# A change to a kernel

A Trainium2 kernel in Tile. Each change is traced through the code before it is run; then its result is given, and at the end why.

## The kernel

This version passes the check below.

~~~python
from contextlib import ExitStack
import concourse.bass as bass
import concourse.tile as tile
from concourse import mybir
from concourse.masks import make_identity
from concourse._compat import with_exitstack
F32 = mybir.dt.float32
I32 = mybir.dt.int32
AF = mybir.ActivationFunctionType
ALU = mybir.AluOpType
AX = mybir.AxisListType
ET = mybir.EngineType
PSUM = bass.MemoryType.PSUM
EPS = 1e-5
HEADS = 16
DH = 64
BIG = 3.0e38
@with_exitstack
def kernel_body(
    ctx: ExitStack,
    tc: tile.TileContext,
    x: bass.AP,
    lat_ctx: bass.AP,
    g_xattn: bass.AP,
    g_ffn: bass.AP,
    ln_m_g: bass.AP,
    ln_m_b: bass.AP,
    ln_l_g: bass.AP,
    ln_l_b: bass.AP,
    wq: bass.AP,
    wkv: bass.AP,
    wout: bass.AP,
    gate_w: bass.AP,
    w1: bass.AP,
    b1: bass.AP,
    w2: bass.AP,
    b2: bass.AP,
    out: bass.AP,
):
    nc = tc.nc
    P = 128
    B, S, D = x.shape
    SC = lat_ctx.shape[1]
    INNER = wq.shape[1]
    E, _, FF = w1.shape
    KD = D // P
    NF = FF // P
    NP = HEADS // 2
    CC = 3
    CP = SC // CC
    NK = SC + S
    T = B * S
    CAP = T
    PADS = E * CAP
    NSLOT = 2 * T // P + E - 1
    C = D + 4
    RG = 4
    chunks = [(c * CP, CP) for c in range(CC)] + [(SC, S)]
    NCK = 4
    KC = (NK + NCK - 1) // NCK
    NKP = NCK * KC
    keys = [(c * KC, min(KC, NK - c * KC)) for c in range(NCK)]
    NG = NP // 2
    outf = out.rearrange("b s d -> (b s) d")
    const = ctx.enter_context(tc.tile_pool(name="const", bufs=1))
    dram = ctx.enter_context(tc.tile_pool(name="dram", bufs=1, space=bass.MemoryType.DRAM))
    acc = dram.tile([T + P, D], F32, name="acc")
    xg = dram.tile([E * CAP + P, C], F32, name="xg")
    b1d = dram.tile([E, P, NF], F32, name="b1d")
    ident = const.tile([P, P], F32, name="ident")
    make_identity(nc, ident)
    nhalf = const.tile([P, 4], F32, name="nhalf")
    nc.gpsimd.memset(nhalf, -0.5)
    rank = const.tile([P, E], F32, name="rank")
    for e in range(E):
        nc.gpsimd.memset(rank[:, e : e + 1], float(E - e))
    eoff = const.tile([P, E], F32, name="eoff")
    for e in range(E):
        nc.gpsimd.memset(eoff[:, e : e + 1], float(e * CAP))
    ones = const.tile([P, P], F32, name="ones")
    nc.gpsimd.memset(ones, 1.0)
    before = const.tile([P, P], F32, name="before")
    nc.gpsimd.memset(before, 1.0)
    nc.gpsimd.affine_select(
        out=before,
        in_=before,
        pattern=[[1, P]],
        compare_op=ALU.is_gt,
        fill=0.0,
        base=0,
        channel_multiplier=-1,
    )
    tok = const.tile([S, B], I32, name="tok")
    nc.gpsimd.iota(tok, pattern=[[S, B]], base=0, channel_multiplier=1)
    pad = const.tile([P, C], F32, name="pad")
    nc.gpsimd.memset(pad, 0.0)
    nc.gpsimd.iota(
        pad[:, D + 1 : D + 2].bitcast(I32), pattern=[[0, 1]], base=T, channel_multiplier=1
    )
    lg = const.tile([S, B, E], F32, name="lg")
    macc = const.tile([S, E], F32, name="macc")
    nc.gpsimd.memset(macc, 0.0)
    tg = const.tile([P, 2], F32, name="tg")
    nc.sync.dma_start(tg[:, 0:1], g_xattn.partition_broadcast(P))
    nc.sync.dma_start(tg[:, 1:2], g_ffn.partition_broadcast(P))
    nc.scalar.activation(tg, tg, AF.Tanh)
    lnrows = const.tile([4 * KD, P], F32, name="lnrows")
    for n, v in enumerate((ln_m_g, ln_m_b, ln_l_g, ln_l_b)):
        nc.sync.dma_start(lnrows[n * KD : (n + 1) * KD, :], v.rearrange("(k p) -> k p", p=P))
    b1rows = const.tile([E * NF, P], F32, name="b1rows")
    gw_sb = const.tile([P, KD, E], F32, name="gw_sb")
    lnT = const.tile([P, 4 * KD], F32, name="lnT")
    b1T = const.tile([P, E * NF], F32, name="b1T")
    def fill(n):
        q = CAP // P
        rows = xg[n * CAP : (n + 1) * CAP, :].rearrange("(q p) c -> p q c", p=P)
        nc.sync.dma_start(rows, pad.unsqueeze(1).to_broadcast([P, q, C]))
    with ExitStack() as at:
        wp = at.enter_context(tc.tile_pool(name="wattn", bufs=1))
        io = at.enter_context(tc.tile_pool(name="io", bufs=3))
        small = at.enter_context(tc.tile_pool(name="small", bufs=3))
        proj = at.enter_context(tc.tile_pool(name="proj", bufs=2))
        rows = at.enter_context(tc.tile_pool(name="rows", bufs=2))
        rt = at.enter_context(tc.tile_pool(name="rt", bufs=2))
        soft = at.enter_context(tc.tile_pool(name="soft", bufs=2))
        ps_m = at.enter_context(tc.tile_pool(name="ps_m", bufs=4, space=PSUM))
        ps_s = at.enter_context(tc.tile_pool(name="ps_s", bufs=2, space=PSUM))
        wq_sb = wp.tile([P, KD, INNER], F32, name="wq_sb")
        wkv_sb = wp.tile([P, KD, 2 * INNER], F32, name="wkv_sb")
        wo_sb = wp.tile([P, NP, D], F32, name="wo_sb")
        xin, cin = {}, {}
        kvT, qT, kT, vv = {}, {}, {}, {}
        outT, lat = {}, {}
        def load(b):
            xin[b] = io.tile([S, 1, D], F32, tag="xin", name=f"xin_{b}", bufs=6)
            nc.sync.dma_start(xin[b][:, 0, :], x[b])
            cin[b] = io.tile([CP, CC, D], F32, tag="cin", name=f"cin_{b}")
            nc.sync.dma_start(cin[b], lat_ctx[b].rearrange("(p c) d -> p c d", c=CC))
        def stat(st, mv, c, src):
            nc.vector.bn_stats(st[:, c, :], src)
            nc.vector.bn_aggr(mv[:, c, :], st[:, c, :])
        def ln_parts(b):
            st = small.tile([CP, CC + 1, 6], F32, tag="stc", name=f"stc_{b}")
            mv = small.tile([CP, CC + 1, 2], F32, tag="mvc", name=f"mvc_{b}")
            rs = small.tile([CP, CC + 2], F32, tag="rsc", name=f"rsc_{b}")
            def latents():
                stat(st[:S], mv[:S], CC, xin[b][:, 0, :])
                gp = nc.gpsimd
                ve = small.tile([CP, CC + 2], F32, tag="vec", name=f"vec_{b}")
                gp.tensor_scalar(ve[:, :CC], mv[:, :CC, 1], EPS, None, ALU.add)
                gp.tensor_tensor(rs[:, :CC], ve[:, :CC], nhalf[:CP, :CC], ALU.pow)
                v, r = mv[:S, CC, 1:2], rs[:S, CC : CC + 1]
                e1, e2 = ve[:S, CC : CC + 1], ve[:S, CC + 1 :]
                gp.tensor_scalar(e1, v, EPS, None, ALU.add)
                gp.tensor_tensor(r, e1, nhalf[:S, :1], ALU.pow)
                gp.tensor_tensor(e2, v, r, ALU.mult)
                gp.tensor_tensor(e2, e2, r, ALU.mult)
                gp.tensor_scalar(e2, e2, EPS, None, ALU.add)
                gp.tensor_tensor(e1, e2, nhalf[:S, :1], ALU.pow)
                gp.tensor_tensor(rs[:S, CC + 1 :], r, e1, ALU.mult)
            def apply(dst, src, rows, c, r):
                nc.vector.tensor_scalar(
                    dst, src, mv[:rows, c, 0:1], rs[:rows, r : r + 1], ALU.subtract, ALU.mult
                )
            def latents_apply():
                lat[b] = io.tile([S, 1, D], F32, tag="lat", name=f"lat_{b}", bufs=2)
                apply(lat[b][:, 0, :], xin[b][:, 0, :], S, CC, CC + 1)
            first = [lambda c=c: stat(st, mv, c, cin[b][:, c, :]) for c in range(CC)]
            then = [
                lambda c=c: apply(cin[b][:, c, :], cin[b][:, c, :], CP, c, c) for c in range(CC)
            ]
            return first + [latents], then + [latents_apply]
        def turn(b, k):
            if b % 2 == 0 and k == 0:
                kvT[b // 2] = proj.tile([P, KD, 2, NK], F32, tag="kvT", name=f"kvT_{b}")
            ps = ps_m.tile([P, 512], F32, tag="m", name=f"ps_turn_{b}_{k}")
            for c, (o, n) in enumerate(chunks):
                src = cin[b][:, c, :] if c < CC else lat[b][:, 0, :]
                nc.tensor.transpose(
                    ps[:, o : o + n], src[:, k * P : (k + 1) * P], ident[:n, :n]
                )
            dst = kvT[b // 2][:, k, b % 2, :]
            for lo, hi, v in ((0, SC, 0), (SC, NK, 2)):
                nc.scalar.activation(
                    dst[:, lo:hi],
                    ps[:, lo:hi],
                    AF.Identity,
                    bias=lnT[:, (v + 1) * KD + k : (v + 1) * KD + k + 1],
                    scale=lnT[:, v * KD + k : v * KD + k + 1],
                )
        def q_unit(g, i):
            if i == 0:
                qT[g] = proj.tile([P, NP, 2, S], F32, tag="qT", name=f"qT_{g}")
            ps = ps_m.tile([P, 2, S], F32, tag="m", name=f"ps_q_{g}_{i}")
            for k in range(KD):
                nc.tensor.matmul(
                    ps,
                    lhsT=wq_sb[:, k, i * P : (i + 1) * P],
                    rhs=kvT[g][:, k, :, SC:NK],
                    start=(k == 0),
                    stop=(k == KD - 1),
                )
            nc.scalar.mul(qT[g][:, i], ps, DH**-0.5)
        def k_unit(b, i):
            ps = ps_m.tile([P, 512], F32, tag="m", name=f"ps_k_{b}_{i}")
            for k in range(KD):
                nc.tensor.matmul(
                    ps[:, :NK],
                    lhsT=wkv_sb[:, k, i * P : (i + 1) * P],
                    rhs=kvT[b // 2][:, k, b % 2, :],
                    start=(k == 0),
                    stop=(k == KD - 1),
                )
            kT[b, i] = proj.tile([P, NK], F32, tag="kT", name=f"kT_{b}_{i}", bufs=9)
            nc.scalar.copy(kT[b, i], ps[:, :NK])
        def v_unit(b, h, c):
            if c == 0:
                vv[b, h] = proj.tile([KC, NCK, 512], F32, tag="vv", name=f"vv_{b}_{h}")
            o, n = keys[c]
            ps = ps_m.tile([P, 512], F32, tag="m", name=f"ps_v_{b}_{h}_{c}")
            for k in range(KD):
                nc.tensor.matmul(
                    ps[:n],
                    lhsT=kvT[b // 2][:, k, b % 2, o : o + n],
                    rhs=wkv_sb[:, k, INNER + h * 512 : INNER + (h + 1) * 512],
                    start=(k == 0),
                    stop=(k == KD - 1),
                )
            nc.scalar.copy(vv[b, h][:n, c, :], ps[:n])
        pss, nmx, ex, sm, exT = {}, {}, {}, {}, {}
        def scores(n):
            b, s = divmod(n, NG)
            for i in (2 * s, 2 * s + 1):
                ps = ps_s.tile([S, 2, 512], F32, tag="s", name=f"ps_s_{b}_{i}")
                for j in range(2):
                    r = slice(j * DH, (j + 1) * DH)
                    nc.tensor.matmul(
                        ps[:, j, :NK],
                        lhsT=qT[b // 2][r, i, b % 2, :],
                        rhs=kT[b, i][r, :],
                        start=True,
                        stop=True,
                    )
                pss[b, i] = ps
            for i in (2 * s, 2 * s + 1):
                nmx[b, i] = soft.tile([S, 2], F32, tag="nmx", name=f"nmx_{b}_{i}", bufs=4)
                nc.vector.tensor_reduce(
                    nmx[b, i], pss[b, i][:, :, :NK], AX.X, ALU.max, negate=True
                )
        def exps(n, p):
            b, s = divmod(n, NG)
            i = 2 * s + p
            ps = pss.pop((b, i))
            t = soft.tile([S, 2, NKP], F32, tag="ex", name=f"ex_{b}_{i}", bufs=4)
            nc.gpsimd.memset(t[:, :, NK:], 0.0)
            sm[b, i] = soft.tile([S, 2], F32, tag="sm", name=f"sm_{b}_{i}", bufs=4)
            for j in range(2):
                nc.scalar.activation(
                    t[:, j, :NK],
                    ps[:, j, :NK],
                    AF.Exp,
                    bias=nmx[b, i][:, j : j + 1],
                    accum_out=sm[b, i][:, j : j + 1],
                )
            ex[b, i] = t
        def norm(n, p):
            b, s = divmod(n, NG)
            i = 2 * s + p
            rc = soft.tile([S, 2], F32, tag="rc", name=f"rc_{b}_{i}", bufs=4)
            nc.vector.reciprocal(rc, sm.pop((b, i)))
            for j in range(2):
                nc.vector.tensor_scalar_mul(
                    ex[b, i][:, j, :NK], ex[b, i][:, j, :NK], rc[:, j : j + 1]
                )
        def turn_attn(n, h):
            b, s = divmod(n, NG)
            i, j = 2 * s + h // 2, h % 2
            ps = ps_m.tile([KC, NCK, S], F32, tag="m", name=f"ps_t_{b}_{i}_{j}")
            for c in range(NCK):
                nc.tensor.transpose(
                    ps[:, c, :], ex[b, i][:, j, c * KC : (c + 1) * KC], ident[:S, :S]
                )
            exT[b, i, j] = soft.tile([KC, NCK, S], F32, tag="exT", name=f"exT_{b}_{i}_{j}", bufs=6)
            nc.vector.tensor_copy(exT[b, i, j], ps)
        def attend(n):
            b, s = divmod(n, NG)
            if s == 0:
                outT[b] = soft.tile([P, NP, S], F32, tag="outT", name=f"outT_{b}")
            ps = ps_m.tile([P, 2, S], F32, tag="m", name=f"ps_o_{b}_{s}")
            for p in range(2):
                i = 2 * s + p
                for c, (_, m) in enumerate(keys):
                    for j in range(2):
                        h = 2 * i + j
                        nc.tensor.matmul(
                            ps[j * DH : (j + 1) * DH, p, :],
                            lhsT=vv[b, h // 8][:m, c, (h % 8) * DH : (h % 8 + 1) * DH],
                            rhs=exT[b, i, j][:m, c, :],
                            start=(c == 0),
                            stop=(c == NCK - 1),
                        )
            nc.scalar.copy(outT[b][:, 2 * s : 2 * s + 2, :], ps)
        xr, sel, topv = {}, {}, {}
        ps_p, rsx, mvx, x1, ps_xn, xT = {}, {}, {}, {}, {}, {}
        def project(b):
            g, j = divmod(b, RG)
            if j == 0:
                xr[g] = rows.tile([S, RG, 2, C], F32, tag="xr", name=f"xr_{g}")
                nc.gpsimd.memset(xr[g][:, :, :, D + 2 :], 0.0)
            ps_p[b] = ps_m.tile([S, D], F32, tag="m", name=f"ps_p_{b}")
            for i in range(NP):
                nc.tensor.matmul(
                    ps_p[b],
                    lhsT=outT[b][:, i, :],
                    rhs=wo_sb[:, i, :],
                    start=(i == 0),
                    stop=(i == NP - 1),
                )
        def residual(b):
            x1[b] = io.tile([S, D], F32, tag="x1", name=f"x1_{b}", bufs=2)
            nc.vector.scalar_tensor_tensor(
                x1[b], ps_p.pop(b), tg[:S, 0:1], xin[b][:, 0, :], ALU.mult, ALU.add
            )
            nc.sync.dma_start(acc[b * S : (b + 1) * S, :], x1[b])
            st = small.tile([S, 1, 6], F32, tag="stx", name=f"stx_{b}")
            mvx[b] = small.tile([S, 1, 2], F32, tag="mvx", name=f"mvx_{b}")
            stat(st, mvx[b], 0, x1[b])
            ve = small.tile([S, 1], F32, tag="vex", name=f"vex_{b}")
            nc.gpsimd.tensor_scalar(ve, mvx[b][:, 0, 1:2], EPS, None, ALU.add)
            rsx[b] = small.tile([S, 1], F32, tag="rsx", name=f"rsx_{b}")
            nc.gpsimd.tensor_tensor(rsx[b], ve, nhalf[:S, :1], ALU.pow)
        def normed(b):
            g, j = divmod(b, RG)
            nc.vector.tensor_scalar(
                xr[g][:, j, 0, :D], x1[b], mvx[b][:, 0, 0:1], rsx[b], ALU.subtract, ALU.mult
            )
            nc.gpsimd.tensor_copy(xr[g][:, j, 1, :D], xr[g][:, j, 0, :D])
        def turn_normed(b):
            g, j = divmod(b, RG)
            ps_xn[b] = ps_m.tile([P, KD, S], F32, tag="m", name=f"ps_xn_{b}")
            for k in range(KD):
                nc.tensor.transpose(
                    ps_xn[b][:, k, :], xr[g][:, j, 0, k * P : (k + 1) * P], ident[:S, :S]
                )
        def normed_out(b):
            xT[b] = io.tile([P, KD, S], F32, tag="xT", name=f"xT_{b}", bufs=2)
            nc.vector.tensor_copy(xT[b], ps_xn.pop(b))
        ps_lg = {}
        def logits_of(b):
            ps_lg[b] = ps_m.tile([S, E], F32, tag="m", name=f"ps_lg_{b}")
            for k in range(KD):
                nc.tensor.matmul(
                    ps_lg[b],
                    lhsT=xT[b][:, k, :],
                    rhs=gw_sb[:, k, :],
                    start=(k == 0),
                    stop=(k == KD - 1),
                )
        def logits_out(b):
            nc.vector.tensor_copy(lg[:, b, :], ps_lg.pop(b))
        def over_e(v):
            return v.unsqueeze(2).to_broadcast([S, RG, E])
        def over_b(v):
            return v.unsqueeze(1).to_broadcast([S, RG, E])
        def first_largest(src, n, g):
            mx = rt.tile([S, RG], F32, tag=f"mx{n}", name=f"mx{n}_{g}")
            nc.vector.tensor_reduce(mx, src, AX.X, ALU.max)
            at = rt.tile([S, RG, E], F32, tag=f"sel{n}", name=f"sel{n}_{g}")
            nc.vector.tensor_tensor(at, src, over_e(mx), ALU.is_equal)
            nc.vector.tensor_tensor(at, at, over_b(rank[:S]), ALU.mult)
            top = rt.tile([S, RG], F32, tag=f"top{n}", name=f"top{n}_{g}")
            nc.vector.tensor_reduce(top, at, AX.X, ALU.max)
            nc.vector.tensor_tensor(at, at, over_e(top), ALU.is_equal)
            return mx, at
        def route_parts(g):
            logits = lg[:, g * RG : (g + 1) * RG, :]
            v = {}
            def new(tag, shape, dtype=F32):
                v[tag] = rt.tile(shape, dtype, tag=tag, name=f"{tag}_{g}")
                return v[tag]
            def first_choice():
                v["m1"], v["s1"] = first_largest(logits, 1, g)
            def second_choice():
                rest = new("rest", [S, RG, E])
                nc.vector.scalar_tensor_tensor(rest, v["s1"], -BIG, logits, ALU.mult, ALU.add)
                v["m2"], v["s2"] = first_largest(rest, 2, g)
                p2 = new("p2", [S, RG])
                nc.vector.tensor_tensor(p2, v["m2"], v["m1"], ALU.subtract)
                nc.scalar.activation(p2, p2, AF.Exp)
            def counts():
                both = new("both", [S, RG, E])
                nc.vector.tensor_tensor(both, v["s1"], v["s2"], ALU.add)
                had = new("had", [S, RG, E])
                nc.vector.tensor_copy(had[:, 0, :], macc)
                for j in range(1, RG):
                    nc.vector.tensor_tensor(
                        had[:, j, :], had[:, j - 1, :], both[:, j - 1, :], ALU.add
                    )
                nc.vector.tensor_tensor(macc, had[:, RG - 1, :], both[:, RG - 1, :], ALU.add)
            def places():
                ps = ps_m.tile([S, RG, E], F32, tag="m", name=f"ps_pos_{g}")
                v["ps"] = ps
                nc.tensor.matmul(
                    ps, lhsT=before[:S, :S], rhs=v["both"], start=True, stop=False
                )
                nc.tensor.matmul(ps, lhsT=ones[:S, :S], rhs=v["had"], start=False, stop=True)
            def gates():
                den = new("den", [S, RG])
                nc.vector.tensor_scalar(den, v["p2"], 1.0, None, ALU.add)
                c1 = new("c1", [S, RG])
                nc.vector.reciprocal(c1, den)
                nc.vector.tensor_scalar(xr[g][:, :, 0, D], c1, tg[:S, 1:2], None, ALU.mult)
                nc.vector.tensor_tensor(
                    xr[g][:, :, 1, D], xr[g][:, :, 0, D], v["p2"], ALU.mult
                )
                for k in range(2):
                    nc.gpsimd.tensor_copy(
                        xr[g][:, :, k, D + 1].bitcast(I32), tok[:, g * RG : (g + 1) * RG]
                    )
            def slots_of():
                place = new("place", [S, RG, E])
                nc.vector.tensor_tensor(place, v["ps"], over_b(eoff[:S]), ALU.add)
                slot = new("slot", [S, 2, RG])
                for k, s in enumerate((v["s1"], v["s2"])):
                    nc.vector.tensor_tensor(s, s, place, ALU.mult)
                    nc.vector.tensor_reduce(slot[:, k, :], s, AX.X, ALU.add)
                sloti = new("sloti", [S, 2, RG], I32)
                nc.vector.tensor_copy(sloti, slot)
                for j in range(RG):
                    for k in range(2):
                        nc.gpsimd.indirect_dma_start(
                            out=xg[:, :],
                            out_offset=bass.IndirectOffsetOnAxis(
                                ap=sloti[:, k, j : j + 1], axis=0
                            ),
                            in_=xr[g][:, j, k, :],
                            in_offset=None,
                        )
            return first_choice, second_choice, counts, places, gates, slots_of
        load(0)
        nc.scalar.dma_start(wq_sb, wq.rearrange("(k p) f -> p k f", p=P))
        load(1)
        for v in range(2):
            nc.scalar.dma_start(
                wkv_sb[:, :, v * INNER : (v + 1) * INNER],
                wkv[:, v * INNER : (v + 1) * INNER].rearrange("(k p) f -> p k f", p=P),
            )
        load(2)
        nc.sync.dma_start(xg[PADS : PADS + P, :], pad)
        nc.sync.dma_start(wo_sb, wout.rearrange("(c p) d -> p c d", p=P))
        nc.sync.dma_start(b1rows, b1.rearrange("e (c p) -> (e c) p", p=P))
        nc.sync.dma_start(gw_sb, gate_w.rearrange("(k p) e -> p k e", p=P))
        ps = ps_m.tile([P, 4 * KD], F32, tag="m", name="ps_ln")
        nc.tensor.transpose(ps, lnrows, ident[: 4 * KD, : 4 * KD])
        nc.vector.tensor_copy(lnT, ps)
        def ln(b):
            for parts in ln_parts(b):
                for part in parts:
                    part()
        for b in range(2):
            ln(b)
            for k in range(KD):
                turn(b, k)
        for i in range(2):
            q_unit(0, i)
            k_unit(0, i)
        scores(0)
        exps(0, 0)
        for i in range(2, 4):
            q_unit(0, i)
            k_unit(0, i)
        exps(0, 1)
        ln(2)
        for c in range(NCK):
            v_unit(0, 0, c)
        norm(0, 0)
        norm(0, 1)
        load(3)
        for i in range(4, 6):
            q_unit(0, i)
        for k in range(KD):
            turn(2, k)
        ps = ps_m.tile([P, E * NF], F32, tag="m", name="ps_b1")
        nc.tensor.transpose(ps, b1rows, ident[: E * NF, : E * NF])
        nc.vector.tensor_copy(b1T, ps)
        nc.sync.dma_start(
            b1d.rearrange("e p c -> p e c"), b1T.rearrange("p (e c) -> p e c", e=E)
        )
        ln_now, ln_then = ln_parts(3)
        for part in ln_now + ln_then:
            part()
        LAST = B * NG
        order = ExitStack()
        order.enter_context(tc.manual_schedule(engines={ET.PE, ET.DVE, ET.Activation, ET.SP}))
        fills = {1: 3, 2: 3, 3: 2}
        filled = 0
        for n in range(LAST):
            b, s = divmod(n, NG)
            if s == 0:
                if b + 4 < B:
                    load(b + 4)
                for _ in range(fills.get(b, 0)):
                    fill(filled)
                    filled += 1
            kb, ks = divmod(n + 2, NG)
            ku = [lambda i=2 * ks + p: k_unit(kb, i) for p in range(2)] if kb < B else []
            if s < 2:
                vu = [lambda c=2 * s + p: v_unit(b, 1, c) for p in range(2)]
            elif b + 1 < B:
                vu = [lambda c=2 * (s - 2) + p: v_unit(b + 1, 0, c) for p in range(2)]
            else:
                vu = []
            g, i = divmod(n + 6, 2 * NG)
            qu = [lambda: q_unit(g, i)] if g < B // 2 else []
            pe = [[], [], [], [], []]
            dve = [[], [], [], []]
            if b % 2 == 1 and s in (1, 2) and b + 3 < B:
                if s == 1:
                    ln_now, ln_then = ln_parts(b + 3)
                for h in range(4):
                    dve[h].append(ln_now[h] if s == 1 else ln_then[h])
            if b % 2 == 1 and s == 3:
                if b + 3 < B:
                    pe[1] += [lambda k=k: turn(b + 3, k) for k in range(KD)]
                if b + 4 < B:
                    ln_now, ln_then = ln_parts(b + 4)
                    for h in range(4):
                        dve[h].append(ln_now[h])
            if b % 2 == 0 and b > 0 and s == 0 and b + 3 < B:
                for h in range(4):
                    dve[h].append(ln_then[h])
            if b % 2 == 0 and s == 1 and b + 3 < B:
                pe[1] += [lambda k=k: turn(b + 3, k) for k in range(KD)]
            if b > 0 and s == 0:
                pe[3].append(lambda: project(b - 1))
                dve[3].append(lambda: residual(b - 1))
            if b > 0 and s == 1:
                dve[0].append(lambda: normed(b - 1))
                pe[2].append(lambda: turn_normed(b - 1))
                dve[2].append(lambda: normed_out(b - 1))
                pe[4].append(lambda: logits_of(b - 1))
            if b > 0 and s == 2:
                dve[0].append(lambda: logits_out(b - 1))
                if b % RG == 0:
                    r = route_parts(b // RG - 1)
                    for h in range(3):
                        dve[h + 1].append(r[h])
            if b > 0 and s == 3 and b % RG == 0:
                pe[0].append(r[3])
                dve[0].append(r[4])
                dve[1].append(r[5])
            if n > 0:
                attend(n - 1)
            more = n + 1 < LAST
            if more:
                scores(n + 1)
                exps(n + 1, 0)
            slots = [vu[:1], qu, ku[:1], vu[1:], ku[1:]]
            for h in range(5):
                for unit in slots[h] + pe[h]:
                    unit()
                if h == 4:
                    break
                turn_attn(n, h)
                for part in dve[h]:
                    part()
                if more and h == 0:
                    exps(n + 1, 1)
                if more and h in (1, 3):
                    norm(n + 1, h // 2)
        attend(LAST - 1)
        order.close()
        b = B - 1
        for part in (project, residual, normed, turn_normed, normed_out, logits_of, logits_out):
            part(b)
        for part in route_parts(B // RG - 1):
            part()
    wpool = ctx.enter_context(tc.tile_pool(name="wexp", bufs=2))
    tiles = ctx.enter_context(tc.tile_pool(name="tiles", bufs=2))
    mp = ctx.enter_context(tc.tile_pool(name="map", bufs=1))
    ps_h = ctx.enter_context(tc.tile_pool(name="ps_h", bufs=4, space=PSUM))
    ps_y = ctx.enter_context(tc.tile_pool(name="ps_y", bufs=2, space=PSUM))
    ps_r = ctx.enter_context(tc.tile_pool(name="ps_r", bufs=2, space=PSUM))
    ps = ps_r.tile([P, E], F32, tag="r", name="ps_count")
    nc.tensor.matmul(ps, lhsT=ones[:S, :], rhs=macc, start=True, stop=True)
    whole = mp.tile([P, E], I32, name="whole")
    nc.vector.tensor_scalar(whole, ps, float(P - 1), None, ALU.add)
    nc.vector.tensor_single_scalar(whole, whole, -P, op=ALU.bitwise_and)
    size = mp.tile([P, E], F32, name="size")
    nc.vector.tensor_copy(size, whole)
    first = mp.tile([P, E + 1], F32, name="first")
    nc.vector.memset(first[:, 0:1], 0.0)
    for e in range(E):
        nc.vector.tensor_tensor(
            first[:, e + 1 : e + 2], first[:, e : e + 1], size[:, e : e + 1], ALU.add
        )
    row = mp.tile([P, 1], F32, name="row")
    nc.gpsimd.iota(
        row, pattern=[[0, 1]], base=0, channel_multiplier=P, allow_small_or_imprecise_dtypes=True
    )
    begun = mp.tile([P, E], F32, name="begun")
    nc.vector.tensor_scalar(begun, first[:, :E], row, None, ALU.is_le)
    where = mp.tile([P, 2], F32, name="where")
    nc.vector.tensor_reduce(where[:, 0:1], begun, AX.X, ALU.add)
    nc.vector.tensor_scalar(where[:, 0:1], where[:, 0:1], -1.0, None, ALU.add)
    nc.vector.tensor_tensor(begun, begun, first[:, :E], ALU.mult)
    base = mp.tile([P, 1], F32, name="base")
    nc.vector.tensor_reduce(base, begun, AX.X, ALU.max)
    nc.vector.tensor_tensor(base, row, base, ALU.subtract)
    nc.vector.scalar_tensor_tensor(
        where[:, 1:2], where[:, 0:1], float(CAP), base, ALU.mult, ALU.add
    )
    used = mp.tile([P, 1], F32, name="used")
    nc.vector.tensor_tensor(used, row, first[:, E : E + 1], ALU.is_lt)
    nc.vector.tensor_scalar(where[:, 1:2], where[:, 1:2], float(-PADS), None, ALU.add)
    nc.vector.tensor_scalar(
        where[:, 1:2], where[:, 1:2], used, float(PADS), ALU.mult, ALU.add
    )
    wherei = mp.tile([P, 2], I32, name="wherei")
    nc.vector.tensor_copy(wherei, where)
    got = {}
    def fetch(t):
        safe = "both are made above from counts that add up to 2 * T"
        e = nc.values_load(
            wherei[t : t + 1, 0:1],
            engines=[ET.SP],
            min_val=0,
            max_val=E - 1,
            skip_runtime_bounds_check_because=safe,
        )
        r = nc.values_load(
            wherei[t : t + 1, 1:2],
            engines=[ET.SP],
            min_val=0,
            max_val=PADS,
            skip_runtime_bounds_check_because=safe,
        )
        xs = tiles.tile([P, C], F32, tag="xs", name=f"xs_{t}", bufs=4)
        nc.sync.dma_start(xs, xg[bass.ds(r, P), :])
        w1t = wpool.tile([P, KD, FF], F32, tag="w1", name=f"w1_{t}")
        nc.sync.dma_start(w1t, w1[bass.ds(e, 1)].rearrange("o (k p) f -> p (o k) f", p=P))
        b1t = wpool.tile([P, NF], F32, tag="b1", name=f"b1_{t}", bufs=3)
        nc.sync.dma_start(b1t, b1d[bass.ds(e, 1)].rearrange("o p c -> p (o c)"))
        w2t = wpool.tile([P, NF, D], F32, tag="w2", name=f"w2_{t}")
        nc.sync.dma_start(w2t, w2[bass.ds(e, 1)].rearrange("o (c p) d -> p (o c) d", p=P))
        b2t = wpool.tile([P, D], F32, tag="b2", name=f"b2_{t}", bufs=3)
        nc.sync.dma_start(b2t, b2[bass.ds(e, 1), :].to_broadcast([P, D]))
        got[t] = (xs, w1t, b1t, w2t, b2t)
    def turn_rows(t):
        xs = got[t][0]
        ps = ps_r.tile([P, KD, P], F32, tag="r", name=f"ps_x_{t}")
        for k in range(KD):
            nc.tensor.transpose(ps[:, k, :], xs[:, k * P : (k + 1) * P], ident)
        xsT = tiles.tile([P, KD, P], F32, tag="xsT", name=f"xsT_{t}")
        nc.vector.tensor_copy(xsT, ps)
        return xsT
    def hidden(t, xsT):
        _, w1t, b1t, _, _ = got[t]
        h = tiles.tile([P, NF, P], F32, tag="h", name=f"h_{t}")
        for f in range(NF):
            ps = ps_h.tile([P, P], F32, tag="h", name=f"ps_h_{t}_{f}")
            for k in range(KD):
                nc.tensor.matmul(
                    ps,
                    lhsT=w1t[:, k, f * P : (f + 1) * P],
                    rhs=xsT[:, k, :],
                    start=(k == 0),
                    stop=(k == KD - 1),
                )
            nc.scalar.activation(h[:, f, :], ps, AF.Gelu, bias=b1t[:, f : f + 1])
        return h
    def combine(t, h):
        xs, _, _, w2t, b2t = got.pop(t)
        ps = ps_y.tile([P, D], F32, tag="y", name=f"ps_y_{t}")
        for f in range(NF):
            nc.tensor.matmul(
                ps, lhsT=h[:, f, :], rhs=w2t[:, f, :], start=(f == 0), stop=(f == NF - 1)
            )
        y = tiles.tile([P, D], F32, tag="y", name=f"y_{t}")
        nc.vector.tensor_tensor(y, ps, b2t, ALU.add)
        nc.vector.tensor_scalar(y, y, xs[:, D : D + 1], None, ALU.mult)
        nc.gpsimd.indirect_dma_start(
            out=acc[:, :],
            out_offset=bass.IndirectOffsetOnAxis(ap=xs[:, D + 1 : D + 2].bitcast(I32), axis=0),
            in_=y,
            in_offset=None,
            compute_op=ALU.add,
        )
    fetch(0)
    fetch(1)
    xsT = turn_rows(0)
    pending = None
    for t in range(NSLOT):
        h = hidden(t, xsT)
        if t + 1 < NSLOT:
            xsT = turn_rows(t + 1)
        if pending is not None:
            combine(*pending)
        pending = (t, h)
        if t + 2 < NSLOT:
            fetch(t + 2)
    combine(*pending)
    half = T // 2
    for n, eng in enumerate((nc.sync, nc.scalar)):
        eng.dma_start(
            outf[n * half : (n + 1) * half, :].rearrange("(p q) d -> p (q d)", p=P),
            acc[n * half : (n + 1) * half, :].rearrange("(p q) d -> p (q d)", p=P),
        )
_INS = [
    "x", "ctx_1024", "g_xattn", "g_ffn",
    "L0_xattn_ln_m_g", "L0_xattn_ln_m_b", "L0_xattn_ln_l_g", "L0_xattn_ln_l_b",
    "L0_xattn_Wq", "L0_xattn_Wkv", "L0_xattn_Wout",
    "L0_ffn_gate_w", "L0_ffn_w1", "L0_ffn_b1", "L0_ffn_w2", "L0_ffn_b2",
]
_OUTS = [((32, 112, 256), "float32")]
def kernel(**inputs):
    import numpy as _np
    import concourse.bacc as _bacc
    import concourse.tile as _tile
    from concourse import mybir as _mybir
    from concourse.bass_utils import run_bass_kernel_spmd as _run
    nc = _bacc.Bacc("TRN2", target_bir_lowering=False, num_devices=1)
    arrays, args = {}, []
    for name in _INS:
        a = _np.ascontiguousarray(inputs[name])
        arrays[f"in_{name}_dram"] = a
        args.append(nc.dram_tensor(f"in_{name}_dram", a.shape, _mybir.dt.from_np(a.dtype), kind="ExternalInput").ap())
    for i, (shape, dtype) in enumerate(_OUTS):
        dt = _mybir.dt.from_np(_np.dtype(dtype))
        args.append(nc.dram_tensor(f"out_{i}_dram", shape, dt, kind="ExternalOutput").ap())
    with _tile.TileContext(nc) as tc:
        kernel_body(tc, *args)
    r = _run(nc, [arrays], core_ids=[0])
    got = tuple(r.results[0][f"out_{i}_dram"] for i in range(len(_OUTS)))
    return got[0]
~~~

## The check

Each version is built for the chip and then run in the instruction-level simulator with its race detector on. The run must end, and the outputs must be finite and agree with the reference within bounds. A version can fail by a data race, a semaphore race, a deadlock, NaN or inf, wrong values, a read of memory that it has not written, or a refusal by the build. The simulator fills memory that was never written with NaN and refuses most reads of bytes that still belong to an earlier tile. Tile gives a tile its slot at its first write; tiles of one tag take their slots in the order in which the code first writes them, while other ready work may be reordered; a deadlock over slots is found when the kernel is built.

## Change 1, to the kernel above

~~~diff
--- before.py
+++ after.py
@@ -101,12 +101,7 @@
     macc = const.tile([S, E], F32, name="macc")
     nc.gpsimd.memset(macc, 0.0)
     tg = const.tile([P, 2], F32, name="tg")
-    nc.sync.dma_start(tg[:, 0:1], g_xattn.partition_broadcast(P))
-    nc.sync.dma_start(tg[:, 1:2], g_ffn.partition_broadcast(P))
-    nc.scalar.activation(tg, tg, AF.Tanh)
     lnrows = const.tile([4 * KD, P], F32, name="lnrows")
-    for n, v in enumerate((ln_m_g, ln_m_b, ln_l_g, ln_l_b)):
-        nc.sync.dma_start(lnrows[n * KD : (n + 1) * KD, :], v.rearrange("(k p) -> k p", p=P))
     b1rows = const.tile([E * NF, P], F32, name="b1rows")
     gw_sb = const.tile([P, KD, E], F32, name="gw_sb")
     lnT = const.tile([P, 4 * KD], F32, name="lnT")
@@ -135,36 +130,32 @@
             xin[b] = io.tile([S, 1, D], F32, tag="xin", name=f"xin_{b}", bufs=6)
             nc.sync.dma_start(xin[b][:, 0, :], x[b])
             cin[b] = io.tile([CP, CC, D], F32, tag="cin", name=f"cin_{b}")
-            nc.sync.dma_start(cin[b], lat_ctx[b].rearrange("(p c) d -> p c d", c=CC))
+            rows = lat_ctx[b].rearrange("(p c) d -> p c d", c=CC)
+            for lo, hi in ((0, S), (S, CP)):
+                nc.sync.dma_start(cin[b][lo:hi], rows[lo:hi])
         def stat(st, mv, c, src):
             nc.vector.bn_stats(st[:, c, :], src)
             nc.vector.bn_aggr(mv[:, c, :], st[:, c, :])
         def ln_parts(b):
             st = small.tile([CP, CC + 1, 6], F32, tag="stc", name=f"stc_{b}")
             mv = small.tile([CP, CC + 1, 2], F32, tag="mvc", name=f"mvc_{b}")
-            rs = small.tile([CP, CC + 2], F32, tag="rsc", name=f"rsc_{b}")
+            rs = small.tile([CP, CC + 1], F32, tag="rsc", name=f"rsc_{b}")
             def latents():
                 stat(st[:S], mv[:S], CC, xin[b][:, 0, :])
                 gp = nc.gpsimd
-                ve = small.tile([CP, CC + 2], F32, tag="vec", name=f"vec_{b}")
+                ve = small.tile([CP, CC + 1], F32, tag="vec", name=f"vec_{b}")
                 gp.tensor_scalar(ve[:, :CC], mv[:, :CC, 1], EPS, None, ALU.add)
                 gp.tensor_tensor(rs[:, :CC], ve[:, :CC], nhalf[:CP, :CC], ALU.pow)
-                v, r = mv[:S, CC, 1:2], rs[:S, CC : CC + 1]
-                e1, e2 = ve[:S, CC : CC + 1], ve[:S, CC + 1 :]
-                gp.tensor_scalar(e1, v, EPS, None, ALU.add)
-                gp.tensor_tensor(r, e1, nhalf[:S, :1], ALU.pow)
-                gp.tensor_tensor(e2, v, r, ALU.mult)
-                gp.tensor_tensor(e2, e2, r, ALU.mult)
-                gp.tensor_scalar(e2, e2, EPS, None, ALU.add)
-                gp.tensor_tensor(e1, e2, nhalf[:S, :1], ALU.pow)
-                gp.tensor_tensor(rs[:S, CC + 1 :], r, e1, ALU.mult)
+                v, e = mv[:S, CC, 1:2], ve[:S, CC:]
+                gp.tensor_scalar(e, v, 1.0 + EPS, EPS * EPS, ALU.mult, ALU.add)
+                gp.tensor_tensor(rs[:S, CC:], e, nhalf[:S, :1], ALU.pow)
             def apply(dst, src, rows, c, r):
                 nc.vector.tensor_scalar(
                     dst, src, mv[:rows, c, 0:1], rs[:rows, r : r + 1], ALU.subtract, ALU.mult
                 )
             def latents_apply():
                 lat[b] = io.tile([S, 1, D], F32, tag="lat", name=f"lat_{b}", bufs=2)
-                apply(lat[b][:, 0, :], xin[b][:, 0, :], S, CC, CC + 1)
+                apply(lat[b][:, 0, :], xin[b][:, 0, :], S, CC, CC)
             first = [lambda c=c: stat(st, mv, c, cin[b][:, c, :]) for c in range(CC)]
             then = [
                 lambda c=c: apply(cin[b][:, c, :], cin[b][:, c, :], CP, c, c) for c in range(CC)
@@ -437,61 +428,78 @@
                             in_offset=None,
                         )
             return first_choice, second_choice, counts, places, gates, slots_of
+        order = ExitStack()
+        order.enter_context(tc.manual_schedule(engines={ET.PE, ET.DVE, ET.Activation, ET.SP}))
         load(0)
-        nc.scalar.dma_start(wq_sb, wq.rearrange("(k p) f -> p k f", p=P))
+        for n, v in enumerate((ln_m_g, ln_m_b, ln_l_g, ln_l_b)):
+            nc.scalar.dma_start(
+                lnrows[n * KD : (n + 1) * KD, :], v.rearrange("(k p) -> k p", p=P)
+            )
+        def weights(eng, dst, src, lo, hi):
+            eng.dma_start(dst[:, :, lo:hi], src[:, lo:hi].rearrange("(k p) f -> p k f", p=P))
+        weights(nc.scalar, wkv_sb, wkv, 0, 2 * P)
         load(1)
-        for v in range(2):
-            nc.scalar.dma_start(
-                wkv_sb[:, :, v * INNER : (v + 1) * INNER],
-                wkv[:, v * INNER : (v + 1) * INNER].rearrange("(k p) f -> p k f", p=P),
-            )
+        weights(nc.scalar, wq_sb, wq, 0, 2 * P)
+        weights(nc.sync, wkv_sb, wkv, 2 * P, INNER)
+        weights(nc.sync, wq_sb, wq, 2 * P, INNER)
+        weights(nc.sync, wkv_sb, wkv, INNER, INNER + 512)
         load(2)
-        nc.sync.dma_start(xg[PADS : PADS + P, :], pad)
+        weights(nc.sync, wkv_sb, wkv, INNER + 512, 2 * INNER)
+        load(3)
+        nc.sync.dma_start(tg[:, 0:1], g_xattn.partition_broadcast(P))
+        nc.sync.dma_start(tg[:, 1:2], g_ffn.partition_broadcast(P))
         nc.sync.dma_start(wo_sb, wout.rearrange("(c p) d -> p c d", p=P))
         nc.sync.dma_start(b1rows, b1.rearrange("e (c p) -> (e c) p", p=P))
         nc.sync.dma_start(gw_sb, gate_w.rearrange("(k p) e -> p k e", p=P))
+        nc.sync.dma_start(xg[PADS : PADS + P, :], pad)
+        (f0, t0), (f1, t1), (f2, t2) = (ln_parts(b) for b in range(3))
+        def do(parts):
+            for part in parts:
+                part()
         ps = ps_m.tile([P, 4 * KD], F32, tag="m", name="ps_ln")
         nc.tensor.transpose(ps, lnrows, ident[: 4 * KD, : 4 * KD])
+        do(f0)
         nc.vector.tensor_copy(lnT, ps)
-        def ln(b):
-            for parts in ln_parts(b):
-                for part in parts:
-                    part()
-        for b in range(2):
-            ln(b)
-            for k in range(KD):
-                turn(b, k)
+        do(f1[:1])
+        do(t0)
+        for k in range(KD):
+            turn(0, k)
+        for i in range(2):
+            k_unit(0, i)
+        do(f1[1:])
+        do(t1)
+        for k in range(KD):
+            turn(1, k)
         for i in range(2):
             q_unit(0, i)
-            k_unit(0, i)
         scores(0)
         exps(0, 0)
-        for i in range(2, 4):
-            q_unit(0, i)
-            k_unit(0, i)
+        q_unit(0, 2)
+        k_unit(0, 2)
+        do(f2)
         exps(0, 1)
-        ln(2)
-        for c in range(NCK):
-            v_unit(0, 0, c)
+        q_unit(0, 3)
+        k_unit(0, 3)
         norm(0, 0)
+        do(t2)
+        v_unit(0, 0, 0)
+        v_unit(0, 0, 1)
         norm(0, 1)
-        load(3)
-        for i in range(4, 6):
-            q_unit(0, i)
+        v_unit(0, 0, 2)
+        q_unit(0, 4)
+        v_unit(0, 0, 3)
+        q_unit(0, 5)
         for k in range(KD):
             turn(2, k)
-        ps = ps_m.tile([P, E * NF], F32, tag="m", name="ps_b1")
-        nc.tensor.transpose(ps, b1rows, ident[: E * NF, : E * NF])
-        nc.vector.tensor_copy(b1T, ps)
-        nc.sync.dma_start(
-            b1d.rearrange("e p c -> p e c"), b1T.rearrange("p (e c) -> p e c", e=E)
-        )
+        def b1_turned():
+            ps = ps_m.tile([P, E * NF], F32, tag="m", name="ps_b1")
+            nc.tensor.transpose(ps, b1rows, ident[: E * NF, : E * NF])
+            nc.vector.tensor_copy(b1T, ps)
+            nc.sync.dma_start(
+                b1d.rearrange("e p c -> p e c"), b1T.rearrange("p (e c) -> p e c", e=E)
+            )
         ln_now, ln_then = ln_parts(3)
-        for part in ln_now + ln_then:
-            part()
         LAST = B * NG
-        order = ExitStack()
-        order.enter_context(tc.manual_schedule(engines={ET.PE, ET.DVE, ET.Activation, ET.SP}))
         fills = {1: 3, 2: 3, 3: 2}
         filled = 0
         for n in range(LAST):
@@ -526,11 +534,17 @@
                     ln_now, ln_then = ln_parts(b + 4)
                     for h in range(4):
                         dve[h].append(ln_now[h])
-            if b % 2 == 0 and b > 0 and s == 0 and b + 3 < B:
+            if b % 2 == 0 and s == 0 and b + 3 < B:
+                for h in range(4):
+                    dve[h] += [ln_then[h]] if b > 0 else [ln_now[h]]
+            if b == 0 and s == 1:
                 for h in range(4):
                     dve[h].append(ln_then[h])
+                nc.scalar.activation(tg, tg, AF.Tanh)
+            if b == 0 and s == 3:
+                dve[2].append(b1_turned)
             if b % 2 == 0 and s == 1 and b + 3 < B:
-                pe[1] += [lambda k=k: turn(b + 3, k) for k in range(KD)]
+                pe[1 if b > 0 else 4] += [lambda k=k: turn(b + 3, k) for k in range(KD)]
             if b > 0 and s == 0:
                 pe[3].append(lambda: project(b - 1))
                 dve[3].append(lambda: residual(b - 1))
~~~

### Trace

1. Hunks in order.
 - Consts: the `tg` loads and Tanh, and the `lnrows` loads, leave the const section.
 - `load`: the `cin` DMA is split into partitions `[0,S)` and `[S,CP)`, with a local name `rows`.
 - `ln_parts`: `rs` and `ve` shrink to `CC+1` columns, seven Pool operations become two, and `latents_apply` uses column `CC`.
 - Prologue: `manual_schedule` opens before `load(0)`. Weights are cut into column pieces on two queues, `load(3)` moves ahead of the computing, and units are re-ordered (tags `m`, `s`, `cin`, `stc`, `mvc`, `rsc`, `vec`, `lat`).
 - `b1_turned` is deferred.
 - Loop: layer norm of b=3, `turn(3)`, Tanh and the b1 turn are placed in b=0.

2. `load`. x is (32,112,256), so B=32, S=112, D=256, KD=2. The shape of `lat_ctx` is not printed. Could `[S:CP)` be empty or `[0:S)` too long? The unchanged `rs[:S, ...]` on a `[CP, ...]` tile needs CP ≥ 112. `nc.gpsimd.memset(t[:, :, NK:], 0.0)` covers something only if NK = 3·CP+112 is not a multiple of 4, which excludes CP=112. CP ≤ 128 by the partitions. So the pieces are 112 rows and a nonempty remainder, together all of `cin[b]`. The source view `rows[lo:hi]` has the same `[n, CC, D]` shape. The name `rows` is local to `load`; `project` still sees the pool.

3. The algebra. Before: r=(v+ε)^-½, e2=v·r²+ε, result r·e2^-½, which is 1/sqrt(v+ε(v+ε)) = 1/sqrt(v(1+ε)+ε²). The new line is `gp.tensor_scalar(e, v, 1.0 + EPS, EPS * EPS, ALU.mult, ALU.add)` followed by pow −½. The value is equal. Shapes are `[S,1]`: `ve[:S, CC:]` with CC+1=4 columns is column 3, as are `rs[:S, CC:]` and the reader `rs[:rows, r:r+1]` with r=CC. All operands are in SBUF, which is legal on Pool. Columns 0..2 are still written by the first two Pool operations, so nothing unwritten is read.

4. Activation queue start. `lnrows` (4 DMAs), then wkv columns 0..256, then wq 0..256. None waits on computing. wkv pieces: 0–256, 256–1024, 1024–1536, 1536–2048 (INNER = 16·64 = 1024). They tile 2048 without a gap. wq: 0–256, 256–1024. `k_unit(0,0..1)` reads wkv 0–256; `v_unit(0,0,c)` reads 1024–1536. All are traced after their writers, so Tile has the dependencies.

5. SP queue, now in code order: load 0, load 1, weights, load 2, weights, `load(3)`, then `tg`, `wo_sb`, `b1rows`, `gw_sb`, `pad`. `cin` has 3 slots, so `cin_3` needs `cin_0` released, and its last readers, `turn(0,0)` and `turn(0,1)`, are traced later. Is there a cycle? `turn(0)` needs `cin_0` (SP, earlier), `lnT` (from `lnrows` on the Activation queue and `ident` from Pool), and `lat_0` (from `xin_0`). No input lies behind `load(3)` on SP. Even if dependencies on `wkv_sb` were taken over the whole tile, every piece precedes `load(3)`. SP stalls there, while PE, DVE and Activation go on and free the slot.

6. DVE order: f0, copy of `lnT`, f1[0], t0, f1[1:], t1, the maxima of `scores(0)`, f2, norm(0,0), t2, norm(0,1). f1[0] needs `cin_1`, f2 needs `cin_2`; both loads precede the blocked `load(3)`. t0 waits on Pool's `rs`, whose inputs are f0's statistics. norm(0,0) needs exps(0,0) on Activation, which needs only q and k units 0 and 1 and the maxima. No backward need appears.

7. PE order and `ps_m` (4 banks): ps_ln, turn(0) ×2, k0, k1, turn(1) ×2, q0, q1, scores, q2, k2, q3, k3, four v units mixed with q4 and q5, turn(2) ×2. Fifth writer k1 reuses ps_ln's slot, released by the DVE copy traced before t0. The others are released by Activation copies issued in the same order. Activation has exps(0,0) before the q2 copy; its inputs are in step 6. exps(0,1) needs `pss[0,1]`, already written. `ps_s` holds 2 tiles of 2 banks, total 8 banks, as before.

8. Tags of 3: `ln_parts(0..2)` creates three sets, and set 3 is first written at n=0, after t0 ended set 0. `lat` has 2: lat_2 follows turn(0), lat_3 follows turn(1). These are reachable.

9. Loop by hand.
 - n=0 (b=0,s=0): `load(4)` wants `cin_1`, freed by turn(1). `dve[h]` gets `ln_now[h]` of b=3. q6, k4, k5 and v(0,1,0..1) run.
 - n=1: `ln_then[h]` in `dve[0..3]`; `turn(3)` sits in `pe[4]`, reached after `dve[3]` has written `lat[3]`. q7 runs.
 - n=2: `q_unit(1,0)` reads both halves of `kvT[1]`: turn(2) from the prologue, turn(3) from n=1. Both written.
 - n=3: `b1_turned` in `dve[2]`; `b1rows` was loaded, one `m` slot is used and freed by a DVE copy.
 - Does anything replace `ln_now` between n=0 and n=1? The reassignments require `b % 2 == 1`, first at n=5, where `ln_parts(4)` starts.
 - n=8 (b=2): `ln_then` of b=5 as before, since `b > 0` selects it; `load(6)` wants `cin_3`, freed at n=1.
 - n=127: b=31 adds no loads or norms; k, v and q lists follow unchanged conditions.

10. Tanh is issued while n=1's lists are built. `tg` is loaded by two SP DMAs after `load(3)`, so Activation waits for `turn(0)`, long past. The first reader is `residual(0)` at n=4, traced after Tanh. Thus neither an unwritten nor an untransformed gate is read.

11. DRAM: the `pad` write to `xg` and `b1d` writes are still traced before the gathers that read them. The Trainium skill says DMAs on one queue are not ordered by it and need the completion semaphore; Tile places that from the traced accesses, also for both `cin` halves.

12. Weighing: no fault was reached. The riskiest access is `load(3)`'s write of `cin_3` into `cin_0`'s slot ahead of the readers in the code; it closes because `turn(0,k)` depends only on SP items before `load(3)`. A smaller doubt is the unprinted CP. The forecast is that the version passes.

Verdict before the run: it passes the check (chance of passing: 85 in 100).

### Result

The version passed the check. It also gave the right result on a Trainium2 chip.

## Why change 1 passed

A near version read memory that it had not written, or went out of bounds:

~~~text
RuntimeError: Attempt to read data for sbuf tensor kvT_2_360 (id: 63) accessed memory that's partially uninitialized
~~~

From that version to this one:

~~~diff
--- before.py
+++ after.py
@@ -544,6 +544,6 @@
             if b == 0 and s == 3:
                 dve[2].append(b1_turned)
-            if b % 2 == 0 and s == (1 if b > 0 else 2) and b + 3 < B:
-                pe[1] += [lambda k=k: turn(b + 3, k) for k in range(KD)]
+            if b % 2 == 0 and s == 1 and b + 3 < B:
+                pe[1 if b > 0 else 4] += [lambda k=k: turn(b + 3, k) for k in range(KD)]
             if b > 0 and s == 0:
                 pe[3].append(lambda: project(b - 1))
~~~

The place that could most easily break is `turn(3)`, which was already in `pe[1]` at n=1 and has to run later once the layer norm of b=3 leaves the prologue. It writes the odd half of `kvT[1]`, the tile named `kvT_2`, and `q_unit(1, 0)` reads both halves through `kvT[g][:, k, :, SC:NK]`. With `g, i = divmod(n + 6, 2 * NG)` and NG = 4, that read comes at n=2, in `slots[1]`.

The near version put `turn(3)` in `pe[1]` at b=0, s=2, the same trip and the same h. `for unit in slots[h] + pe[h]` runs the `slots` part first, so `q_unit(1, 0)` read the odd half before anything wrote it. The message says `kvT_2_360` is "partially uninitialized", which fits, as `turn(2)` had filled the even half. It does not name the reader; `q_unit(1, 0)` is the likely one.

The passing line uses s=1 and `pe[1 if b > 0 else 4]`. At n=1, `dve[3]` runs `latents_apply` for b=3 at h=3, then `turn(3)` runs at h=4, one trip ahead of the query unit. `pe[1]` at n=1 would come before `lat[3]` exists (not run).

The deciding rule, from the code and the message, is that Tile tracks accesses in the order traced, so when the first writer of some bytes is traced after their reader, that reader is left with unwritten bytes.

The trace in hindsight. The forecast was right, and step 9 decided it: "turn(2) from the prologue, turn(3) from n=1. Both written", with `turn(3)` in `pe[4]` after `dve[3]`. That is the ordering the near version lacks, although step 12 ranked `load(3)` as the riskiest access instead. Step 2 inferred CP from slices and a memset, since the shape of `lat_ctx` is not printed; the pass settles that both pieces of the `cin` load work, not the value of CP. The pass also settles the doubt over `load(3)` waiting for a `cin` slot.

To carry over. When the producer of one half of a shared tile is moved later in a software-pipelined loop, find the trip and the position within the trip of the first reader of the whole tile. Check that the producer is traced earlier, and after its own inputs.
